# Modulated transformer layer with causal linear attention and a gated feed-forward

A Trainium2 kernel in raw Bass, and a series of changes to it. Each change is traced through the code, then its result is given.

The attention phase walks 16 groups of four 128-row tiles. `groups` unrolls the first and last two groups and runs the rest in a `Fori`, two groups a trip. Each engine has its own queue, and within a block every hand-over between queues is a counted semaphore. While group g goes through scores, masks, numerators, running state and output projection, the same queues project group g + 1 and normalise, transpose and split group g + 2 into `xt_hi` and `xt_lo`. `xf` shares the bytes of `z_relu`, and the transposes share PSUM banks with the projections (`pj`) and the denominators (`den_tp`). The feed-forward phase then reads `x_mid` and runs gate, up and down products in the same style.

## The inputs

The reference program's inputs, by name, type and shape:

~~~text
L0_attn_x: float32 [1, 8192, 512]
L0_attn_W_qkv: float32 [512, 1536]
L0_attn_b_qkv: float32 [1536]
L0_attn_W_out: float32 [512, 512]
L0_attn_b_out: float32 [512]
L0_ffn_w_gate: int32 [1536, 512]
L0_ffn_w_up: int32 [1536, 512]
L0_ffn_w_down: int32 [512, 1536]
L0_c: float32 [1, 512]
L0_wmod: float32 [512, 3072]
~~~

## The kernel

This version passes the check below. Parts that the changes do not touch are left out, as marked.

~~~python
from contextlib import ExitStack
import numpy as np
import concourse.bass as bass
from concourse import mybir
F32 = mybir.dt.float32
F32R = mybir.dt.float32r
I32 = mybir.dt.int32
ALU = mybir.AluOpType
ACT = mybir.ActivationFunctionType
AX = mybir.AxisListType
P = 128
L = 8192
D = 512
HID = 1536
E = 32
C = D // P
HB = HID // P
HPC = P // E
GT = 4
GN = GT * P
NG = L // GN
UNITS = 3 * C
EPS_LN = 1e-5
EPS_FEAT = 1e-4
EPS_DEN = 1e-6
Q_SCALE = float(E) ** -0.5
EXACT = 4096.0
SA, CA, SB, CB = range(4)
W_SCALE = float(np.float32(1.0 / 127.0))
def wait(eng, sem, value):
    if not isinstance(value, int) or value > 0:
        eng.wait_ge(sem, value)
def groups(eng, first, last, body):
    for g in range(first):
        body(g, g % 2)
    with eng.Fori(first // 2, last // 2) as pair:
        for parity in range(2):
            body(pair * 2 + parity, parity)
    for g in range(last, NG):
        body(g, g % 2)
def build(nc, x, w_qkv, b_qkv, b_cols, w_out, b_out, w_gate_t, w_up_t, w_down_t, c_vec, w_mod, out):
    top = ExitStack()
    with top:
        def sem(name):
            return top.enter_context(nc.semaphore(name))
        def sbuf(stack, name, shape, dt=F32):
            return stack.enter_context(nc.sbuf_tensor(name, shape, dt))
        def psum(stack, name, shape):
            return stack.enter_context(nc.psum_tensor(name, shape, F32))
        x_mid = nc.dram_tensor("x_mid", (L, D), F32, kind="Internal").ap()
# ... lines 51 to 73 left out
def setup(nc, sem, sbuf, psum, ident, gb_row, mod_col, half_neg, w_hi, w_lo, ga_row, gabo_row,
          bv_row, qk_bias, causal, head_diag, head_ones, w_qkv, b_qkv, b_cols, w_out, b_out, c_vec, w_mod):
    SAm, CAm, GAm, SBm, CBm, GBm = range(6)
    with ExitStack() as s:
# ... lines 78 to 94 left out
        with nc.Block() as block:
            @block.sync
            def _(sp):
                sp.dma_start(c_col[:, :], c_vec).then_inc(c_in, 16)
                for i, m in enumerate(order):
                    wait(sp, mod_mm, i - 1)
                    sp.dma_start(wm[:, i % 2, :, :],
                                 w_mod[:, m * D:(m + 1) * D].rearrange("(c p) n -> p c n", p=P)).then_inc(wm_in[m], 16)
            @block.gpsimd
            def _(pool):
                pool.memset(ident[:, :], 0.0).then_inc(pool_chain, 1)
                pool.memset(causal[:, :], 1.0).then_inc(pool_chain, 1)
                pool.wait_ge(pool_chain, 2)
# ... lines 108 to 112 left out
            def _(act):
# ... lines 114 to 120 left out
                act.wait_ge(c_in, 16)
                act.activation(c_exp[:, :], c_col[:, :], ACT.Exp, scale=-1.0).then_inc(c_neg_exp, 1)
                for k in range(C):
                    act.wait_ge(w_in[k], 32)
                    act.activation(w_hi[:, k, :], w_raw[:, k, :], ACT.Copy).then_inc(hi_done, 1)
            @block.vector
            def _(dve):
# ... lines 128 to 172 left out
            def _(pe):
                pe.wait_ge(c_ready, 1)
                for i, m in enumerate(order):
# ... lines 176 to 180 left out
                    else:
                        for c in range(C):
                            for k in range(C):
                                mm = pe.matmul(banks[:, i, c:c + 1], wm[:, i % 2, k, c * P:(c + 1) * P],
                                               c_col[:, k:k + 1], start=(k == 0), stop=(k == C - 1))
                    mm.then_inc(mod_mm, 1)
def ffn_pieces(w_gate_t, w_up_t, w_down_t):
    pieces = [w[k * P:(k + 1) * P, :] for w in (w_gate_t, w_up_t) for k in range(C)]
    return pieces + [w_down_t[k * 3 * P:(k + 1) * 3 * P, :].rearrange("(h p) n -> p h n", p=P) for k in range(C)]
def attention(nc, sem, sbuf, psum, ident, mod_col, half_neg, w_hi, w_lo, xt_hi, xt_lo, ga_row, gabo_row,
              bv_row, qk_bias, causal, head_diag, head_ones, wide, x, w_gate_t, w_up_t, w_down_t, x_mid):
    WQ, WK, WV, WO = 0, D, 2 * D, 3 * D
    with ExitStack() as s:
        xg = sbuf(s, "xg", [P, GT, D])
        stats = sbuf(s, "stats", [P, GT, 6])
        mean_var = sbuf(s, "mean_var", [P, GT, 2])
        var_eps = sbuf(s, "var_eps", [P, GT])
        rstd = sbuf(s, "rstd", [P, GT])
        z_exp = sbuf(s, "z_exp", [P, 2, GN])
        z_relu = sbuf(s, "z_relu", [P, 2, GN])
        xf = z_relu
        qt = [sbuf(s, f"qt{i}", [P, C, GN]) for i in range(2)]
        kt = [sbuf(s, f"kt{i}", [P, C, GN]) for i in range(2)]
        v = [sbuf(s, f"v{i}", [P, GT, D]) for i in range(2)]
        k_sum = sbuf(s, "k_sum", [P, C, GN])
        prod = sbuf(s, "prod", [P, GN])
        prod_hi = sbuf(s, "prod_hi", [P, GN], F32R)
        prod_lo = sbuf(s, "prod_lo", [P, GN], F32R)
        r_den = [sbuf(s, f"r_den{i}", [P, C, GN]) for i in range(2)]
        q_diag = sbuf(s, "q_diag", [P, C, HPC, P])
        probs = sbuf(s, "probs", [P, C, HPC * P])
        kv_diag = sbuf(s, "kv_diag", [P, C, P])
        k_tok = sbuf(s, "k_tok", [P, 2, D])
        a_t = sbuf(s, "a_t", [P, D])
        a_hi = sbuf(s, "a_hi", [P, D], F32R)
        a_lo = sbuf(s, "a_lo", [P, D], F32R)
        x_res = sbuf(s, "x_res", [P, 2, D])
        y = sbuf(s, "y", [P, 2, D])
        ones = sbuf(s, "ones_col", [P, 1])
        most = sbuf(s, "most", [P, 3 * C])
        beyond = sbuf(s, "beyond", [P, 1])
        pj = psum(s, "pj", [P, 2, 512])
        sc = psum(s, "sc", [P, 2, 512])
        num = psum(s, "num", [P, 512])
        state = psum(s, "state", [P, 512])
        den_tp = psum(s, "den_tp", [P, 512])
        kt_op = psum(s, "kt_op", [P, 512])
        turn_bank = [pj[:, 0, :], den_tp[:, :], pj[:, 1, :], den_tp[:, :]]
        init_done, pool_passed, dve_passed = sem("init_done"), sem("pool_passed"), sem("dve_passed")
        x_in, xr_in, y_out = sem("x_in"), [sem(f"xr_in{i}") for i in range(2)], [sem(f"y_out{i}") for i in range(2)]
        ln_chain, var_ready, rstd_ready, xn_ready = sem("ln_chain"), sem("var_ready"), sem("rstd_ready"), sem("xn_ready")
        xt_ps, xf_ready, xt_hi_done, xt_lo_done = sem("xt_ps"), sem("xf_ready"), sem("xt_hi_done"), sem("xt_lo_done")
        raw_in = [sem(f"raw_in{i}") for i in range(3)]
        ffn_w_ready, most_ready, beyond_ready, beyond_ps, wide_ready = (
            sem("ffn_w_ready"), sem("most_ready"), sem("beyond_ready"), sem("beyond_ps"), sem("wide_ready"))
        pj_ready, exp_ready, relu_ready, emin_ready, phi_ready = (sem("pj_ready"), sem("exp_ready"), sem("relu_ready"),
                                                                  sem("emin_ready"), sem("phi_ready"))
        v_ready, ksum_ready, prod_ready, prod_hi_ready, prod_lo_ready = (
            sem("v_ready"), sem("ksum_ready"), sem("prod_ready"), sem("prod_hi_ready"), sem("prod_lo_ready"))
        den_ps, den_ready, rden_ready = sem("den_ps"), sem("den_ready"), sem("rden_ready")
# ... lines 241 to 248 left out
        RAW = 3
        raw = [buf[:, :, :].rearrange("p c n -> p (c n)")[:, 0:HID].bitcast(I32) for buf in (qt[0], kt[0], v[0])]
        pieces = ffn_pieces(w_gate_t, w_up_t, w_down_t)
        def unit_of(u):
            return (u % 2, u // 2) if u < 2 * C else (2, u - 2 * C)
        block = s.enter_context(nc.Block())
        @block.sync
        def _(sp):
            def load_group(g):
                wait(sp, xt_ps, C * g)
                sp.dma_start(xg[:, :, :], x_groups[g, :, :, :] if isinstance(g, int) else
                             x_groups[bass.ds(g, 1), :, :, :].rearrange("a p t d -> (a p) t d")).then_inc(x_in, 16)
# ... lines 261 to 280 left out
            def group(g, parity):
                if not isinstance(g, int) or g + 2 < NG:
                    load_group(g + 2)
                elif g + 2 == NG:
                    sp.wait_ge(y_out[0], 16 * GT // 2)
                    sp.wait_ge(y_out[1], 16 * GT // 2)
                    sp.wait_ge(xt_ps, C * NG)
                    sp.dma_start(xg[:, :, :], mid_groups[0, :, :, :]).then_inc(x_in, 16)
                for t in range(GT):
                    tile = g * GT + t
                    load_residual(tile, t % 2)
                    if not isinstance(tile, int) or tile > 0:
                        store(tile - 1, (t + 1) % 2)
                    if isinstance(g, int) and g == NG - 1:
                        for i in range(3 * t, 3 * t + 3):
                            load_piece(i)
# ... lines 297 to 301 left out
        def _(pool):
# ... lines 303 to 305 left out
            def exp_part(g, n):
# ... lines 307 to 309 left out
                pool.tensor_scalar(z_exp[:, n % 2, :], z_exp[:, n % 2, :], 1.0, EPS_FEAT, ALU.min,
                                   ALU.add).then_inc(emin_ready, 1)
            def q_times_sum(g, parity, c):
                wait(pool, ksum_ready, g * C + c + 1)
                wait(pool, phi_ready, g * 2 * C + 2 * c + 2)
                wait(pool, prod_lo_ready, g * C + c)
                pool.tensor_tensor(out=prod[:, :], in0=k_sum[:, c, :], in1=qt[parity][:, c, :],
                                   op=ALU.mult).then_inc(prod_ready, 1)
            def prod_low(g, c):
                wait(pool, prod_hi_ready, g * C + c + 1)
# ... lines 320 to 325 left out
            def residual(tile, slot, uses):
                wait(pool, xr_in[slot], 16 * (uses + 1))
                pool.tensor_tensor(out=x_res[:, slot, :], in0=x_res[:, slot, :], in1=gabo_row[:, :],
                                   op=ALU.add).then_inc(xr_ready, 1)
                wait(pool, xr_ready, tile + 1)
                wait(pool, y_gated, tile + 1)
                pool.tensor_tensor(out=y[:, slot, :], in0=y[:, slot, :], in1=x_res[:, slot, :],
                                   op=ALU.add).then_inc(y_ready, 1)
            def last_residual(g, t):
                tile = g * GT + t - 1
# ... lines 336 to 344 left out
            def group(g, parity):
                ahead = not isinstance(g, int) or g + 1 < NG
                two_ahead = not isinstance(g, int) or g + 2 <= NG
                n = g + 1
                if ahead:
                    exp_part(n, 0)
                last_residual(g, 0)
                if ahead:
                    exp_part(n, 1)
                    q_times_sum(n, 1 - parity, 0)
                a_low(g * GT)
                if ahead:
                    exp_part(n, 2)
                    prod_low(n, 0)
                    exp_part(n, 3)
                    exp_part(n, 4)
                    q_times_sum(n, 1 - parity, 1)
                last_residual(g, 1)
                if ahead:
                    exp_part(n, 5)
                    prod_low(n, 1)
                a_low(g * GT + 1)
                if ahead:
                    exp_part(n, 6)
                    exp_part(n, 7)
                    q_times_sum(n, 1 - parity, 2)
                    prod_low(n, 2)
                if two_ahead:
                    rstd_of(g + 2)
                if ahead:
                    q_times_sum(n, 1 - parity, 3)
                last_residual(g, 2)
                if ahead:
                    prod_low(n, 3)
                a_low(g * GT + 2)
                last_residual(g, 3)
                a_low(g * GT + 3)
            groups(pool, 2, NG - 2, group)
            residual(NG * GT - 1, 1, NG * 2 - 1)
        @block.scalar
        def _(act):
            def xt_high(g, c):
                shift, scale = (SB, CB) if isinstance(g, int) and g == NG else (SA, CA)
                wait(act, xt_ps, g * C + c + 1)
                if c < 2:
                    wait(act, phi_ready, g * 2 * C)
                else:
                    wait(act, xt_lo_done, g * C + c - 1)
                act.activation(xf[:, c % 2, :], turn_bank[c], ACT.Identity, bias=mod_col[:, shift, c:c + 1],
                               scale=mod_col[:, scale, c:c + 1]).then_inc(xf_ready, 1)
                wait(act, xf_ready, g * C + c + 1)
                act.activation(xt_hi[:, c, :], xf[:, c % 2, :], ACT.Copy).then_inc(xt_hi_done, 1)
            def exp_relu(g, n):
                kind, c = unit_of(n)
                bias, scale = qk_bias[:, 1 - kind, c:c + 1], (1.0, Q_SCALE)[kind]
                wait(act, pj_ready, g * UNITS + n + 1)
                wait(act, phi_ready, g * 2 * C + n - 1)
                act.activation(z_exp[:, n % 2, :], pj[:, n % 2, :], ACT.Exp, bias=bias, scale=scale).then_inc(exp_ready, 1)
                act.activation(z_relu[:, n % 2, :], pj[:, n % 2, :], ACT.Relu, bias=bias, scale=scale).then_inc(relu_ready, 1)
            def prod_high(g, c):
                wait(act, prod_ready, g * C + c + 1)
                wait(act, den_ps, g * C + c)
                act.activation(prod_hi[:, :], prod[:, :], ACT.Copy).then_inc(prod_hi_ready, 1)
            def den_out(g, parity, c):
                wait(act, den_ps, g * C + c + 1)
                act.activation(r_den[parity][:, c, :], den_tp[:, :], ACT.Copy, bias=EPS_DEN).then_inc(den_ready, 1)
            def q_blocks(tile, g, parity, t):
                wait(act, phi_ready, (g + 1) * 2 * C)
                wait(act, sc_ready, tile * C)
                for h in range(HPC):
                    rows = slice(h * E, (h + 1) * E)
                    ins = act.activation(q_diag[rows, :, h, :], qt[parity][rows, :, t * P:(t + 1) * P], ACT.Copy)
                ins.then_inc(qdiag_ready, 1)
            def k_rows(tile, t):
                wait(act, kt_ps, tile + 1)
                wait(act, state_ready, tile - 1)
                act.activation(k_tok[:, t % 2, :], kt_op[:, :], ACT.Copy).then_inc(ktok_ready, 1)
            def a_high(tile):
                wait(act, a_ready, tile + 1)
                wait(act, op_ready, tile)
                act.activation(a_hi[:, :], a_t[:, :], ACT.Copy).then_inc(a_hi_ready, 1)
            def ffn_weights(t):
                for i in range(3 * t, min(3 * t + 3, 2 * C)):
                    act.wait_ge(raw_in[i % RAW], 16 * (i // RAW + 1))
                    if i == 0:
                        act.wait_ge(pj_ready, NG * UNITS)
                    act.activation((w_hi if i < C else w_lo)[:, i % C, 0:HID], raw[i % RAW],
                                   ACT.Copy).then_inc(ffn_w_ready, 1)
            act.wait_ge(init_done, 1)
            for c in range(C):
# ... lines 435 to 443 left out
            def group(g, parity):
# ... lines 445 to 472 left out
                    exp_relu(n, 7)
                    den_out(n, other, 1)
                    prod_high(n, 2)
                    den_out(n, other, 2)
                    prod_high(n, 3)
                k_rows(g * GT + 2, 2)
                q_blocks(g * GT + 3, g, parity, 3)
                a_high(g * GT + 2)
                if last:
                    ffn_weights(2)
                if ahead:
                    den_out(n, other, 3)
                if two_ahead:
                    xt_high(g + 2, 0)
                    xt_high(g + 2, 1)
                k_rows(g * GT + 3, 3)
                if ahead:
                    q_blocks(g * GT + 4, n, other, 0)
                a_high(g * GT + 3)
                if last:
                    ffn_weights(3)
                if two_ahead:
                    xt_high(g + 2, 2)
                    xt_high(g + 2, 3)
            groups(act, 2, NG - 2, group)
        @block.vector
        def _(dve):
            def norm_stats(g):
                wait(dve, x_in, 16 * (g + 1))
                for t in range(GT):
                    ins = dve.bn_stats(stats[:, t, :], xg[:, t, :])
                ins.then_inc(ln_chain, 1)
            def norm_var(g):
                wait(dve, ln_chain, 2 * g + 1)
                wait(dve, xn_ready, g)
                if not isinstance(g, int):
                    dve.sem_inc(dve_passed, 1)
                for t in range(GT):
                    ins = dve.bn_aggr(mean_var[:, t, :], stats[:, t, :])
                ins.then_inc(ln_chain, 1)
                wait(dve, ln_chain, 2 * g + 2)
                dve.tensor_scalar(var_eps[:, :], mean_var[:, :, 1], EPS_LN, None, ALU.add).then_inc(var_ready, 1)
            def norm_x(g):
                wait(dve, rstd_ready, g + 1)
                for t in range(GT):
                    ins = dve.tensor_scalar(xg[:, t, :], xg[:, t, :], mean_var[:, t, 0:1], rstd[:, t:t + 1],
                                            ALU.subtract, ALU.mult)
                ins.then_inc(xn_ready, 1)
            def xt_low(g, c):
                wait(dve, xt_hi_done, g * C + c + 1)
                dve.tensor_tensor(out=xt_lo[:, c, :], in0=xf[:, c % 2, :], in1=xt_hi[:, c, :].bitcast(F32),
                                  op=ALU.subtract).then_inc(xt_lo_done, 1)
            def feature(g, parity, n):
                kind, c = unit_of(n)
                to = (kt, qt)[kind][parity]
                wait(dve, emin_ready, g * 2 * C + n + 1)
                wait(dve, relu_ready, g * 2 * C + n + 1)
                dve.tensor_tensor(out=to[:, c, :], in0=z_exp[:, n % 2, :], in1=z_relu[:, n % 2, :],
                                  op=ALU.add).then_inc(phi_ready, 1)
                if kind == 0:
                    wait(dve, phi_ready, g * 2 * C + n + 1)
                    wait(dve, prod_ready, (g - 1) * C + c + 1)
                    first = isinstance(g, int) and g == 0
                    dve.tensor_tensor_scan(k_sum[:, c, :], to[:, c, :], to[:, c, :],
                                           0.0 if first else k_sum[:, c, GN - 1:GN],
                                           ALU.add, ALU.bypass).then_inc(ksum_ready, 1)
            def v_rows(g, parity, t):
                wait(dve, pj_ready, g * UNITS + 2 * C + t + 1)
                dve.tensor_tensor(out=v[parity][:, t, :], in0=pj[:, t % 2, :], in1=bv_row[:, :],
                                  op=ALU.add).then_inc(v_ready, 1)
            def recip(g, parity, c):
                wait(dve, den_ready, g * C + c + 1)
                dve.reciprocal(r_den[parity][:, c, :], r_den[parity][:, c, :]).then_inc(rden_ready, 1)
            def mask(tile, c):
                wait(dve, sc_ready, tile * C + c + 1)
                dve.tensor_tensor(out=probs[:, c, :].rearrange("p (h i) -> p h i", h=HPC),
                                  in0=sc[:, c % 2, :].rearrange("p (h i) -> p h i", h=HPC),
                                  in1=causal[:, :].rearrange("p (a i) -> p a i", a=1).broadcast_to([P, HPC, P]),
                                  op=ALU.mult).then_inc(probs_ready, 1)
            def divide(tile, g, parity, t):
                wait(dve, num_ready, tile + 1)
                wait(dve, rden_ready, (g + 1) * C)
                wait(dve, a_lo_ready, tile)
                dve.tensor_tensor(out=a_t[:, :].rearrange("p (c i) -> p c i", c=C),
                                  in0=num[:, :].rearrange("p (c i) -> p c i", c=C),
                                  in1=r_den[parity][:, :, t * P:(t + 1) * P], op=ALU.mult).then_inc(a_ready, 1)
            def state_out(tile):
                wait(dve, state_ready, tile + 1)
                dve.tensor_tensor(out=kv_diag[:, :, :], in0=state[:, :].rearrange("p (c f) -> p c f", c=C),
                                  in1=head_diag[:, :].rearrange("p (a f) -> p a f", a=1).broadcast_to([P, C, P]),
                                  op=ALU.mult).then_inc(kv_ready, 1)
            def gate_y(tile, slot, uses):
                wait(dve, op_ready, tile + 1)
                wait(dve, y_out[slot], 16 * uses)
                dve.tensor_tensor(out=y[:, slot, :], in0=kt_op[:, :], in1=ga_row[:, :],
                                  op=ALU.mult).then_inc(y_gated, 1)
            def gate_last(g, t):
                tile = g * GT + t - 1
                if not isinstance(tile, int) or tile >= 0:
                    gate_y(tile, (t + 1) % 2, g * 2 + (t - 1) // 2)
            def ffn_sizes(t):
                for i in range(3 * t, 3 * t + 3):
                    dve.wait_ge(raw_in[i % RAW], 16 * (i // RAW + 1))
                    dve.tensor_reduce(most[:, i:i + 1], raw[i % RAW], AX.X, ALU.max,
                                      apply_absolute_value=True).then_inc(most_ready, 1)
            dve.memset(ones[:, :], 1.0)
            dve.memset(q_diag[:, :, :, :], 0.0)
            dve.memset(kv_diag[:, :, :], 0.0).then_inc(init_done, 1)
            for g in range(2):
                norm_stats(g)
                norm_var(g)
                norm_x(g)
                if g == 0:
                    for c in range(C):
                        xt_low(0, c)
                    for n in range(2 * C):
                        feature(0, 0, n)
                    for t in range(GT):
                        v_rows(0, 0, t)
            recip(0, 0, 0)
            recip(0, 0, 1)
            for c in range(C):
                xt_low(1, c)
            def group(g, parity):
                ahead = not isinstance(g, int) or g + 1 < NG
                two_ahead = not isinstance(g, int) or g + 2 <= NG
                n = g + 1
                other = 1 - parity
                for t in range(GT):
                    tile = g * GT + t
                    mask(tile, 0)
                    mask(tile, 1)
                    if t == 0:
                        recip(g, parity, 2)
                    elif t == 2 and ahead:
                        recip(n, other, 1)
                    if ahead and t < 2:
                        feature(n, other, 4 * t)
                    elif ahead and t == 2:
                        v_rows(n, other, 0)
                    elif ahead and t == 3:
                        v_rows(n, other, 3)
                    gate_last(g, t)
                    mask(tile, 2)
                    mask(tile, 3)
                    if t == 0:
                        recip(g, parity, 3)
                    elif t == 1 and ahead:
                        recip(n, other, 0)
                    if ahead and t < 2:
                        feature(n, other, 4 * t + 1)
                    elif ahead and t == 2:
                        v_rows(n, other, 1)
                    elif two_ahead and t == 3:
                        xt_low(g + 2, 0)
                        xt_low(g + 2, 1)
                    if two_ahead and t == 1:
                        norm_stats(g + 2)
                    divide(tile, g, parity, t)
                    if ahead and t < 2:
                        feature(n, other, 4 * t + 2)
                    elif ahead and t == 2:
                        v_rows(n, other, 2)
                    elif two_ahead and t == 3:
                        xt_low(g + 2, 2)
                    state_out(tile)
                    if two_ahead and t == 1:
                        norm_var(g + 2)
                    if ahead and t < 2:
                        feature(n, other, 4 * t + 3)
                    elif two_ahead and t == 3:
                        xt_low(g + 2, 3)
                    if two_ahead and t == 2:
                        norm_x(g + 2)
                    if isinstance(g, int) and g == NG - 1:
                        ffn_sizes(t)
            groups(dve, 2, NG - 2, group)
            dve.wait_ge(most_ready, 3 * C)
            dve.tensor_reduce(beyond[:, :], most[:, :], AX.X, ALU.max).then_inc(beyond_ready, 1)
            dve.wait_ge(beyond_ready, 1)
            dve.tensor_scalar(beyond[:, :], beyond[:, :], EXACT, None, ALU.is_gt).then_inc(beyond_ready, 1)
            gate_y(NG * GT - 1, 1, NG * 2 - 1)
            dve.wait_ge(beyond_ps, 1)
            dve.tensor_scalar(wide[:, :], pj[0:1, 0, 0:1], 0.5, None, ALU.is_gt).then_inc(wide_ready, 1)
            dve.wait_ge(wide_ready, 1)
        @block.tensor
        def _(pe):
            def x_turn(g, c):
                wait(pe, xn_ready, g + 1)
                if c == 0:
                    wait(pe, v_ready, (g - 1) * C + 3)
                elif c == 1:
                    wait(pe, den_ready, g * C)
                elif c == 2:
                    wait(pe, v_ready, g * C)
                else:
                    wait(pe, xf_ready, g * C + 2)
                for t in range(GT):
                    mm = pe.transpose(turn_bank[c][:, t * P:(t + 1) * P], xg[:, t, c * P:(c + 1) * P], ident[:, :])
                mm.then_inc(xt_ps, 1)
            def project(g, u):
                kind, c = unit_of(u)
                if u == 0:
                    wait(pe, xt_lo_done, (g + 1) * C)
                if u < 2:
                    pass
                elif u < 2 * C + 2:
                    wait(pe, relu_ready, g * 2 * C + u - 1)
                else:
                    wait(pe, v_ready, g * C + u - 2 * C - 1)
                to = pj[:, u % 2, :]
                passes = [(hi_w, hi_x, k) for hi_w, hi_x in ((1, 1), (1, 0), (0, 1)) for k in range(C)]
                for i, (hi_w, hi_x, k) in enumerate(passes):
                    w = w_hi if hi_w else w_lo
                    xt = xt_hi if hi_x else xt_lo
                    if kind == 2:
                        mm = pe.matmul(to, xt[:, k, c * P:(c + 1) * P], w[:, k, WV:WV + D],
                                       start=(i == 0), stop=(i == len(passes) - 1))
                    else:
                        at = (WK, WQ)[kind] + c * P
                        mm = pe.matmul(to, w[:, k, at:at + P], xt[:, k, :],
                                       start=(i == 0), stop=(i == len(passes) - 1))
                mm.then_inc(pj_ready, 1)
            def denominators(g, c):
                wait(pe, prod_lo_ready, g * C + c + 1)
                if c == 0:
                    wait(pe, xf_ready, (g + 1) * C)
                else:
                    wait(pe, den_ready, g * C + c)
                pe.matmul(den_tp[:, :], head_ones[:, :], prod_hi[:, :], start=True, stop=False)
                pe.matmul(den_tp[:, :], head_ones[:, :], prod_lo[:, :], start=False, stop=True).then_inc(den_ps, 1)
            def scores(tile, parity, t, c):
                if c == 0:
                    wait(pe, qdiag_ready, tile + 1)
                wait(pe, probs_ready, tile * C + c - 1)
                pe.matmul(sc[:, c % 2, :], kt[parity][:, c, t * P:(t + 1) * P],
                          q_diag[:, c, :, :].rearrange("p h i -> p (h i)"), start=True, stop=True).then_inc(sc_ready, 1)
            def k_turn(tile, parity, t):
                wait(pe, y_gated, tile)
                for c in range(C):
                    mm = pe.transpose(kt_op[:, c * P:(c + 1) * P], kt[parity][:, c, t * P:(t + 1) * P], ident[:, :])
                mm.then_inc(kt_ps, 1)
            def numerators(tile, g, parity, t):
                wait(pe, kv_ready, tile)
                wait(pe, a_ready, tile)
                for c in range(C):
                    pe.matmul(num[:, c * P:(c + 1) * P], kv_diag[:, c, :], qt[parity][:, c, t * P:(t + 1) * P],
                              start=(c == 0), stop=False, skip_group_check=True)
                wait(pe, v_ready, g * C + t + 1)
                for c in range(C):
                    wait(pe, probs_ready, tile * C + c + 1)
                    for h in range(HPC):
                        f = c * P + h * E
                        mm = pe.matmul(num[h * E:(h + 1) * E, c * P:(c + 1) * P], v[parity][:, t, f:f + E],
                                       probs[:, c, h * P:(h + 1) * P], start=False, stop=(c == C - 1),
                                       skip_group_check=True)
                mm.then_inc(num_ready, 1)
            def add_state(tile, parity, t):
                wait(pe, ktok_ready, tile + 1)
                for c in range(C):
                    f = slice(c * P, (c + 1) * P)
                    mm = pe.matmul(state[:, f], k_tok[:, t % 2, f], v[parity][:, t, f], start=False, stop=False,
                                   skip_group_check=True)
                mm.then_inc(state_ready, 1)
            def out_project(tile):
                wait(pe, a_lo_ready, tile + 1)
                wait(pe, ktok_ready, tile + 1)
                passes = [(a, w, c) for a, w in ((a_hi, w_hi), (a_hi, w_lo), (a_lo, w_hi)) for c in range(C)]
                for i, (a, w, c) in enumerate(passes):
                    mm = pe.matmul(kt_op[:, :], a[:, c * P:(c + 1) * P], w[:, c, WO:WO + D],
                                   start=(i == 0), stop=(i == len(passes) - 1))
                mm.then_inc(op_ready, 1)
            pe.wait_ge(init_done, 1)
            pe.matmul(state[:, :], kv_diag[:, 0, :], q_diag[:, 0, :, :].rearrange("p h i -> p (h i)"),
# ... lines 747 to 751 left out
                if u >= 3 and u % 2:
                    if (u - 3) // 2 < C:
                        denominators(0, (u - 3) // 2)
            for c in range(C):
                x_turn(1, c)
            def group(g, parity):
                ahead = not isinstance(g, int) or g + 1 < NG
                two_ahead = not isinstance(g, int) or g + 2 <= NG
                n = g + 1
                for t in range(GT):
                    tile = g * GT + t
                    def fill(i):
                        if 4 * t + i < UNITS - 1 and ahead:
                            project(n, 4 * t + i)
                        elif t == 3:
                            if i == 0 and ahead:
                                project(n, UNITS - 1)
                            if two_ahead:
                                for c in ((), (0, 1), (2,), (3,))[i]:
                                    x_turn(g + 2, c)
                    scores(tile, parity, t, 0)
                    scores(tile, parity, t, 1)
                    fill(0)
                    if t == 1 and ahead:
                        denominators(n, 0)
                    if not isinstance(tile, int) or tile > 0:
                        out_project(tile - 1)
                    scores(tile, parity, t, 2)
                    scores(tile, parity, t, 3)
                    fill(1)
                    if t == 2 and ahead:
                        denominators(n, 2)
                    k_turn(tile, parity, t)
                    numerators(tile, g, parity, t)
                    fill(2)
                    if t == 1 and ahead:
                        denominators(n, 1)
                    add_state(tile, parity, t)
                    fill(3)
                    if t == 2 and ahead:
                        denominators(n, 3)
            groups(pe, 2, NG - 2, group)
            out_project(NG * GT - 1)
            pe.wait_ge(beyond_ready, 2)
            pe.matmul(pj[0:1, 0, 0:1], beyond[:, :], ones[:, :], start=True, stop=True).then_inc(beyond_ps, 1)
def feed_forward(nc, sem, sbuf, psum, ident, mod_col, half_neg, w_hi, w_lo, xt_hi0, xt_lo0, wide, gb_row,
                 w_gate_t, w_up_t, w_down_t, x_mid, out):
    with ExitStack() as s:
# ... lines 800 to 844 left out
            def group(g, parity):
                if isinstance(g, int) and g == 0:
                    pass
                elif not isinstance(g, int) or g + 1 < NG:
                    load(g + 1, 1 - parity)
                for t in range(GT):
                    tile = g * GT + t
                    wait(sp, y_ready, tile + 1)
                    sp.dma_start(out_tiles[tile, :, :] if isinstance(tile, int) else
                                 out_tiles[bass.ds(tile, 1), :, :].rearrange("a p d -> (a p) d"),
                                 y[:, t % 2, :]).then_inc(y_out[t % 2], 16)
# ... lines 856 to 859 left out
        def _(pool):
# ... lines 861 to 867 left out
            def group(g, parity):
                for j in range(HB):
                    h_low(g, j)
                    if j == 1 and (not isinstance(g, int) or g + 1 < NG):
                        rstd_of(g + 1)
                if isinstance(g, int) and g == 0:
                    pool.wait_ge(x_in[0], 16)
                for t in range(GT):
                    wait(pool, y_gated, g * GT + t + 1)
                    pool.tensor_tensor(out=y[:, t % 2, :], in0=y[:, t % 2, :], in1=xg[parity][:, t, :],
                                       op=ALU.add).then_inc(y_ready, 1)
            groups(pool, 2, NG - 2, group)
        def words(act, src, to, done):
            act.dma_start(h[:, 0, :].bitcast(I32), src).then_inc(int_in, 16)
            act.wait_ge(int_in, 16 * (done + 1))
            act.activation(gate[:, 0, :], h[:, 0, :].bitcast(I32), ACT.Copy).then_inc(word_ready, 1)
            act.wait_ge(word_ready, done + 1)
            act.dma_start(to.bitcast(F32), gate[:, 0, :]).then_inc(w_moved, 16)
            act.wait_ge(w_moved, 16 * (done + 1))
        @block.scalar
        def _(act):
            def xt_high(g, parity, c):
                wait(act, xt_ps, (g - 1) * C + c + 1)
                wait(act, xt_lo_done, (g - 1) * C + c - 1)
                act.activation(xf[:, c % 2, :], tp[:, c % 2, :], ACT.Identity, bias=mod_col[:, SB, c:c + 1],
                               scale=mod_col[:, CB, c:c + 1]).then_inc(xf_ready, 1)
                wait(act, xf_ready, (g - 1) * C + c + 1)
                act.activation(xt_hi[parity][:, c, :], xf[:, c % 2, :], ACT.Copy).then_inc(xt_hi_done, 1)
            flag = act.value_load(wide[0:1, 0:1])
            with act.If(flag > 0):
# ... lines 898 to 916 left out
            def group(g, parity):
                for j in range(HB):
                    n = g * HB + j
                    wait(act, gate_ps, n + 1)
                    wait(act, h_ready, n - 1)
                    act.activation(gate[:, j % 2, :], gu[:, 2 * (j % 2), :], ACT.Silu,
                                   scale=W_SCALE).then_inc(gate_ready, 1)
                    wait(act, h_ready, n + 1)
                    act.activation(h_hi[:, j, :], h[:, j % 2, :], ACT.Copy).then_inc(h_hi_ready, 1)
                    if j >= 4 and j < 8 and (not isinstance(g, int) or g + 1 < NG):
                        xt_high(g + 1, 1 - parity, j - 4)
# ... lines 928 to 930 left out
            def norm_stats(g, parity):
                wait(dve, x_in[parity], 16 * (g // 2 + 1) if isinstance(g, int) else g * 8 + (16 - 8 * parity))
                wait(dve, ln_chain, 2 * (g - 1))
                for t in range(GT):
                    ins = dve.bn_stats(stats[:, t, :], xg[parity][:, t, :])
                ins.then_inc(ln_chain, 1)
                wait(dve, ln_chain, 2 * (g - 1) + 1)
                wait(dve, xn_ready, g - 1)
                if not isinstance(g, int):
                    dve.sem_inc(dve_passed, 1)
                for t in range(GT):
                    ins = dve.bn_aggr(mean_var[:, t, :], stats[:, t, :])
                ins.then_inc(ln_chain, 1)
                wait(dve, ln_chain, 2 * g)
                dve.tensor_scalar(var_eps[:, :], mean_var[:, :, 1], EPS_LN, None, ALU.add).then_inc(var_ready, 1)
            def norm_x(g, parity):
                wait(dve, rstd_ready, g)
                wait(dve, xt_ps, (g - 1) * C)
                for t in range(GT):
                    ins = dve.tensor_scalar(xn[:, t, :], xg[parity][:, t, :], mean_var[:, t, 0:1], rstd[:, t:t + 1],
                                            ALU.subtract, ALU.mult)
                ins.then_inc(xn_ready, 1)
            def xt_low(g, parity, c):
                wait(dve, xt_hi_done, (g - 1) * C + c + 1)
                dve.tensor_tensor(out=xt_lo[parity][:, c, :], in0=xf[:, c % 2, :], in1=xt_hi[parity][:, c, :].bitcast(F32),
                                  op=ALU.subtract).then_inc(xt_lo_done, 1)
            def group(g, parity):
                ahead = not isinstance(g, int) or g + 1 < NG
                for j in range(HB):
                    n = g * HB + j
                    wait(dve, up_ps, n + 1)
                    wait(dve, gate_ready, n + 1)
                    wait(dve, h_lo_ready, n - 1)
                    dve.tensor_tensor(out=h[:, j % 2, :], in0=gu[:, 2 * (j % 2) + 1, :], in1=gate[:, j % 2, :],
                                      op=ALU.mult).then_inc(h_ready, 1)
                    if ahead and j == 0:
                        norm_stats(g + 1, 1 - parity)
                    if ahead and j == 2:
                        norm_x(g + 1, 1 - parity)
                    if ahead and 4 <= j < 8:
                        xt_low(g + 1, 1 - parity, j - 4)
                for t in range(GT):
                    wait(dve, dn_ps, g * GT + t + 1)
                    wait(dve, y_out[t % 2], g * 32 + 16 * (t // 2))
                    dve.tensor_tensor(out=y[:, t % 2, :], in0=dn[:, t % 2, :], in1=gb_row[:, :],
                                      op=ALU.mult).then_inc(y_gated, 1)
# ... lines 977 to 979 left out
            def x_turn(g, c):
                wait(pe, xn_ready, g)
                wait(pe, xf_ready, (g - 1) * C + c - 1)
                for t in range(GT):
                    mm = pe.transpose(tp[:, c % 2, t * P:(t + 1) * P], xn[:, t, c * P:(c + 1) * P], ident[:, :])
                mm.then_inc(xt_ps, 1)
# ... lines 986 to 1005 left out
                def group(g, parity):
                    wait(pe, xt_lo_done, g * C)
                    for j in range(HB):
                        n = g * HB + j
                        wait(pe, gate_ready, n - 1)
                        hidden(g, parity, j, wg, 2 * (j % 2), gate_ps)
                        wait(pe, h_ready, n - 1)
                        hidden(g, parity, j, wu, 2 * (j % 2) + 1, up_ps)
                        if 4 <= j < 8 and (not isinstance(g, int) or g + 1 < NG):
                            x_turn(g + 1, j - 4)
                    for t in range(GT):
                        down(g, t)
# ... lines 1018 to 1024 left out
_INS = ["L0_attn_x", "L0_attn_W_qkv", "L0_attn_b_qkv", "L0_attn_W_out", "L0_attn_b_out",
        "L0_ffn_w_gate", "L0_ffn_w_up", "L0_ffn_w_down", "L0_c", "L0_wmod"]
_TURNED = ("L0_ffn_w_gate", "L0_ffn_w_up", "L0_ffn_w_down", "L0_c")
def kernel(**inputs):
# ... lines 1029 to 1032 left out
    for name in _INS:
# ... lines 1034 to 1039 left out
        for label, a in layouts:
            arrays[label] = np.ascontiguousarray(a)
            args.append(nc.dram_tensor(label, a.shape, mybir.dt.from_np(a.dtype), kind="ExternalInput").ap())
    out = nc.dram_tensor("out", (1, L, D), F32, kind="ExternalOutput").ap()
# ... lines 1044 to 1047 left out
~~~

## The check

Each version is built for the chip and then run in the instruction-level simulator with its race detector on. The run must end, and the outputs must be finite and agree with the reference within bounds. A version can fail by a data race (a PSUM bank conflict among them), a semaphore race, a deadlock, NaN or inf, wrong values, a read of memory that it has not written, or a refusal by the build. The simulator fills memory that was never written with NaN and refuses most reads of bytes that still belong to an earlier tile.

## Change 1, to the kernel above

~~~diff
--- before.py
+++ after.py
@@ -196,9 +196,9 @@
         mean_var = sbuf(s, "mean_var", [P, GT, 2])
         var_eps = sbuf(s, "var_eps", [P, GT])
         rstd = sbuf(s, "rstd", [P, GT])
+        xf = sbuf(s, "xf", [P, GN])
         z_exp = sbuf(s, "z_exp", [P, 2, GN])
         z_relu = sbuf(s, "z_relu", [P, 2, GN])
-        xf = z_relu
         qt = [sbuf(s, f"qt{i}", [P, C, GN]) for i in range(2)]
         kt = [sbuf(s, f"kt{i}", [P, C, GN]) for i in range(2)]
         v = [sbuf(s, f"v{i}", [P, GT, D]) for i in range(2)]
@@ -225,7 +225,6 @@
         state = psum(s, "state", [P, 512])
         den_tp = psum(s, "den_tp", [P, 512])
         kt_op = psum(s, "kt_op", [P, 512])
-        turn_bank = [pj[:, 0, :], den_tp[:, :], pj[:, 1, :], den_tp[:, :]]
         init_done, pool_passed, dve_passed = sem("init_done"), sem("pool_passed"), sem("dve_passed")
         x_in, xr_in, y_out = sem("x_in"), [sem(f"xr_in{i}") for i in range(2)], [sem(f"y_out{i}") for i in range(2)]
         ln_chain, var_ready, rstd_ready, xn_ready = sem("ln_chain"), sem("var_ready"), sem("rstd_ready"), sem("xn_ready")
@@ -386,14 +385,11 @@
             def xt_high(g, c):
                 shift, scale = (SB, CB) if isinstance(g, int) and g == NG else (SA, CA)
                 wait(act, xt_ps, g * C + c + 1)
-                if c < 2:
-                    wait(act, phi_ready, g * 2 * C)
-                else:
-                    wait(act, xt_lo_done, g * C + c - 1)
-                act.activation(xf[:, c % 2, :], turn_bank[c], ACT.Identity, bias=mod_col[:, shift, c:c + 1],
+                wait(act, xt_lo_done, g * C + c)
+                act.activation(xf[:, :], den_tp[:, :], ACT.Identity, bias=mod_col[:, shift, c:c + 1],
                                scale=mod_col[:, scale, c:c + 1]).then_inc(xf_ready, 1)
                 wait(act, xf_ready, g * C + c + 1)
-                act.activation(xt_hi[:, c, :], xf[:, c % 2, :], ACT.Copy).then_inc(xt_hi_done, 1)
+                act.activation(xt_hi[:, c, :], xf[:, :], ACT.Copy).then_inc(xt_hi_done, 1)
             def exp_relu(g, n):
                 kind, c = unit_of(n)
                 bias, scale = qk_bias[:, 1 - kind, c:c + 1], (1.0, Q_SCALE)[kind]
@@ -520,7 +516,7 @@
                 ins.then_inc(xn_ready, 1)
             def xt_low(g, c):
                 wait(dve, xt_hi_done, g * C + c + 1)
-                dve.tensor_tensor(out=xt_lo[:, c, :], in0=xf[:, c % 2, :], in1=xt_hi[:, c, :].bitcast(F32),
+                dve.tensor_tensor(out=xt_lo[:, c, :], in0=xf[:, :], in1=xt_hi[:, c, :].bitcast(F32),
                                   op=ALU.subtract).then_inc(xt_lo_done, 1)
             def feature(g, parity, n):
                 kind, c = unit_of(n)
@@ -610,8 +606,8 @@
                         feature(n, other, 4 * t)
                     elif ahead and t == 2:
                         v_rows(n, other, 0)
-                    elif ahead and t == 3:
-                        v_rows(n, other, 3)
+                    elif two_ahead and t == 3:
+                        xt_low(g + 2, 0)
                     gate_last(g, t)
                     mask(tile, 2)
                     mask(tile, 3)
@@ -624,7 +620,6 @@
                     elif ahead and t == 2:
                         v_rows(n, other, 1)
                     elif two_ahead and t == 3:
-                        xt_low(g + 2, 0)
                         xt_low(g + 2, 1)
                     if two_ahead and t == 1:
                         norm_stats(g + 2)
@@ -640,6 +635,8 @@
                         norm_var(g + 2)
                     if ahead and t < 2:
                         feature(n, other, 4 * t + 3)
+                    elif ahead and t == 2:
+                        v_rows(n, other, 3)
                     elif two_ahead and t == 3:
                         xt_low(g + 2, 3)
                     if two_ahead and t == 2:
@@ -660,22 +657,18 @@
             def x_turn(g, c):
                 wait(pe, xn_ready, g + 1)
                 if c == 0:
-                    wait(pe, v_ready, (g - 1) * C + 3)
-                elif c == 1:
                     wait(pe, den_ready, g * C)
-                elif c == 2:
-                    wait(pe, v_ready, g * C)
                 else:
-                    wait(pe, xf_ready, g * C + 2)
-                for t in range(GT):
-                    mm = pe.transpose(turn_bank[c][:, t * P:(t + 1) * P], xg[:, t, c * P:(c + 1) * P], ident[:, :])
+                    wait(pe, xf_ready, g * C + c)
+                for t in range(GT):
+                    mm = pe.transpose(den_tp[:, t * P:(t + 1) * P], xg[:, t, c * P:(c + 1) * P], ident[:, :])
                 mm.then_inc(xt_ps, 1)
             def project(g, u):
                 kind, c = unit_of(u)
                 if u == 0:
                     wait(pe, xt_lo_done, (g + 1) * C)
                 if u < 2:
-                    pass
+                    wait(pe, v_ready, (g - 1) * C + u + 3)
                 elif u < 2 * C + 2:
                     wait(pe, relu_ready, g * 2 * C + u - 1)
                 else:
@@ -761,14 +754,10 @@
                 for t in range(GT):
                     tile = g * GT + t
                     def fill(i):
-                        if 4 * t + i < UNITS - 1 and ahead:
+                        if t < 3 and ahead:
                             project(n, 4 * t + i)
-                        elif t == 3:
-                            if i == 0 and ahead:
-                                project(n, UNITS - 1)
-                            if two_ahead:
-                                for c in ((), (0, 1), (2,), (3,))[i]:
-                                    x_turn(g + 2, c)
+                        elif t == 3 and two_ahead:
+                            x_turn(g + 2, i)
                     scores(tile, parity, t, 0)
                     scores(tile, parity, t, 1)
                     fill(0)
~~~

The change gives xf its own single buffer, sends every x_turn through den_tp instead of turn_bank, and moves the last project and v_rows of each group to t == 2. Two things are to be checked: whether every reader of den_tp finishes before x_turn or denominators writes it again, and whether the t == 3 order of x_turn, xt_high and xt_low lets every wait around xf be met.

Both writers of `den_tp` are on the tensor engine, and both readers, `xt_high` and `den_out`, on the scalar engine. `x_turn(g, 0)` waits for `den_ready` at `g * C`, so every earlier `den_out` has read; with c > 0 it waits for `xf_ready` at `g * C + c`, which the read in the previous `xt_high` raises. `denominators(g, 0)` waits for `xf_ready` at `(g + 1) * C`, the later ones for `den_ready` at `g * C + c`. Every write of the bank follows the last read. In `pj`, `project(g, u)` with u < 2 now waits for `v_ready` at `(g - 1) * C + u + 3`, which the last read of its bank raises.

`xt_high` waits for `xt_lo_done` at `g * C + c`, so the previous `xt_low`, and through `xt_hi_done` the copy before it, have left the single `xf`. At t == 3 the first `x_turn` precedes the `out_project` that `gate_last` needs, the second precedes `numerators`, the third precedes `add_state`. On the vector queue `xt_low` 0 stands before `gate_last`, 1 before `divide`, 2 before `state_out`, 3 after it. The third `xt_high` stands behind `a_high`, which that `divide` feeds. No circle forms.

Verdict: it passes the check.

Result: the version passed the check.

## Change 2, to the kernel above

This one passes the check and is taken as given; a later change starts from it.

~~~diff
--- before.py
+++ after.py
@@ -518,6 +518,15 @@
                     ins = dve.tensor_scalar(xg[:, t, :], xg[:, t, :], mean_var[:, t, 0:1], rstd[:, t:t + 1],
                                             ALU.subtract, ALU.mult)
                 ins.then_inc(xn_ready, 1)
+            def xt_full(g, c):
+                shift, scale = (SB, CB) if isinstance(g, int) and g == NG else (SA, CA)
+                wait(dve, xt_ps, g * C + c + 1)
+                if c < 2:
+                    wait(dve, phi_ready, g * 2 * C)
+                else:
+                    wait(dve, xt_lo_done, g * C + c - 1)
+                dve.tensor_scalar(xf[:, c % 2, :], turn_bank[c], mod_col[:, scale, c:c + 1],
+                                  mod_col[:, shift, c:c + 1], ALU.mult, ALU.add).then_inc(xf_ready, 1)
             def xt_low(g, c):
                 wait(dve, xt_hi_done, g * C + c + 1)
                 dve.tensor_tensor(out=xt_lo[:, c, :], in0=xf[:, c % 2, :], in1=xt_hi[:, c, :].bitcast(F32),
~~~

## Change 3, on top of change 2

~~~diff
--- before.py
+++ after.py
@@ -482,17 +482,17 @@
                     ffn_weights(2)
                 if ahead:
                     den_out(n, other, 3)
+                    q_blocks(g * GT + 4, n, other, 0)
                 if two_ahead:
                     xt_high(g + 2, 0)
                     xt_high(g + 2, 1)
                 k_rows(g * GT + 3, 3)
-                if ahead:
-                    q_blocks(g * GT + 4, n, other, 0)
+                if two_ahead:
+                    xt_high(g + 2, 2)
                 a_high(g * GT + 3)
                 if last:
                     ffn_weights(3)
                 if two_ahead:
-                    xt_high(g + 2, 2)
                     xt_high(g + 2, 3)
             groups(act, 2, NG - 2, group)
         @block.vector
@@ -531,6 +531,12 @@
                 wait(dve, xt_hi_done, g * C + c + 1)
                 dve.tensor_tensor(out=xt_lo[:, c, :], in0=xf[:, c % 2, :], in1=xt_hi[:, c, :].bitcast(F32),
                                   op=ALU.subtract).then_inc(xt_lo_done, 1)
+            def x_by_feature(g):
+                for c in range(C + 1):
+                    if c < C:
+                        xt_full(g, c)
+                    if c > 0:
+                        xt_low(g, c - 1)
             def feature(g, parity, n):
                 kind, c = unit_of(n)
                 to = (kt, qt)[kind][parity]
@@ -592,16 +598,15 @@
                 norm_var(g)
                 norm_x(g)
                 if g == 0:
-                    for c in range(C):
-                        xt_low(0, c)
+                    x_by_feature(0)
                     for n in range(2 * C):
                         feature(0, 0, n)
                     for t in range(GT):
                         v_rows(0, 0, t)
             recip(0, 0, 0)
             recip(0, 0, 1)
-            for c in range(C):
-                xt_low(1, c)
+            recip(0, 0, 2)
+            x_by_feature(1)
             def group(g, parity):
                 ahead = not isinstance(g, int) or g + 1 < NG
                 two_ahead = not isinstance(g, int) or g + 2 <= NG
@@ -612,43 +617,43 @@
                     mask(tile, 0)
                     mask(tile, 1)
                     if t == 0:
-                        recip(g, parity, 2)
-                    elif t == 2 and ahead:
-                        recip(n, other, 1)
-                    if ahead and t < 2:
-                        feature(n, other, 4 * t)
-                    elif ahead and t == 2:
-                        v_rows(n, other, 0)
-                    elif ahead and t == 3:
+                        recip(g, parity, 3)
+                    elif ahead and t < 3:
+                        feature(n, other, 4 * t - 1)
+                        if t == 2:
+                            recip(n, other, 0)
+                    elif ahead:
+                        recip(n, other, 2)
                         v_rows(n, other, 3)
                     gate_last(g, t)
                     mask(tile, 2)
                     mask(tile, 3)
-                    if t == 0:
-                        recip(g, parity, 3)
-                    elif t == 1 and ahead:
-                        recip(n, other, 0)
                     if ahead and t < 2:
+                        feature(n, other, 4 * t)
+                        if two_ahead and t == 1:
+                            norm_stats(g + 2)
                         feature(n, other, 4 * t + 1)
                     elif ahead and t == 2:
+                        v_rows(n, other, 0)
                         v_rows(n, other, 1)
+                        recip(n, other, 1)
                     elif two_ahead and t == 3:
+                        xt_full(g + 2, 0)
+                        xt_full(g + 2, 1)
                         xt_low(g + 2, 0)
+                        xt_full(g + 2, 2)
                         xt_low(g + 2, 1)
-                    if two_ahead and t == 1:
-                        norm_stats(g + 2)
                     divide(tile, g, parity, t)
-                    if ahead and t < 2:
-                        feature(n, other, 4 * t + 2)
-                    elif ahead and t == 2:
-                        v_rows(n, other, 2)
-                    elif two_ahead and t == 3:
+                    if two_ahead and t == 3:
+                        xt_full(g + 2, 3)
                         xt_low(g + 2, 2)
                     state_out(tile)
                     if two_ahead and t == 1:
                         norm_var(g + 2)
                     if ahead and t < 2:
-                        feature(n, other, 4 * t + 3)
+                        feature(n, other, 4 * t + 2)
+                    elif ahead and t == 2:
+                        v_rows(n, other, 2)
                     elif two_ahead and t == 3:
                         xt_low(g + 2, 3)
                     if two_ahead and t == 2:
@@ -776,7 +781,7 @@
                             if i == 0 and ahead:
                                 project(n, UNITS - 1)
                             if two_ahead:
-                                for c in ((), (0, 1), (2,), (3,))[i]:
+                                for c in ((), (0, 1, 2), (3,), ())[i]:
                                     x_turn(g + 2, c)
                     scores(tile, parity, t, 0)
                     scores(tile, parity, t, 1)
~~~

The change calls xt_full from the vector engine, directly and through x_by_feature, and reorders feature, recip, v_rows, q_blocks, xt_high and x_turn. Two things are to be checked: whether each xf[:, c % 2, :] has a single writer for each g and c, or writers that semaphores order, and whether xf_ready rises at the rate that the waits in xt_high, x_turn and denominators assume.

`xt_high` still writes `xf[:, c % 2, :]`, and `xt_full` now writes the same slot for the same g and c. `x_by_feature(0)` calls `xt_full(0, 0)`, and the `xt_low(0, 0)` behind it needs the `xt_hi_done` 1 that `xt_high(0, 0)` raises, so both run. Both wait for `xt_ps` 1 and neither for the other: two unordered writers.

`xf_ready` rises by 8 for a group instead of 4, so `x_turn(0, 3)`, which waits for 2, can be released by the two writers of c = 0 alone.

The first fault lies at the source. `turn_bank[0]` is `pj[:, 0, :]`, one 2 KiB bank, and after `xt_ps` 1 both engines are free to read it at once. The Trainium skill's page "PSUM — Partial Sum Buffer" states that two engines on one bank and quadrant collide, reads against reads included, and that colliding reads mostly get wrong data. Each instruction reads its source before it writes, so this conflict precedes the double write of `xf`.

Verdict: it fails with a data race.

Result: the version failed with a data race.

~~~text
PsumBankConflict: PSUM bank conflict (core 0): Activation READ(pj) and the earlier DVE READ(pj) both use PSUM bank 0, partitions 0-31, and nothing orders them: the earlier instruction is DVE instruction #55 and engine Activation is only synchronized with DVE instructions through #54. Two engines may not access one 2048-byte PSUM bank within the same 32-partition quadrant at the same time, reads included and whether or not their bytes overlap (here partitions 0-127 on DVE and 0-127 on Activation): the bank is one single-ported RAM per partition and the hardware does not arbitrate. On trn2 the NEFF runs to completion and NRT reports TRAINIUM_NC_ERROR_TYPE_PSUM_COLLISION (NRT_EXEC_COMPLETED_WITH_ERR, code 1004), a colliding read can return corrupted data and a colliding Activation or DVE write is mostly dropped; measured for every pairing of a PE write, an Activation read or write and a DVE read or write in one block, clean across quadrants and across banks. Order the two with a semaphore wait, or put them on different banks. (neuron-cc's scheduler fences such pairs, in a pass concourse does not run; Tile serializes the accesses to each PSUM bank.)
[cut]
~~~

## Change 4, on top of change 1

~~~diff
--- before.py
+++ after.py
@@ -606,8 +606,8 @@
                         feature(n, other, 4 * t)
                     elif ahead and t == 2:
                         v_rows(n, other, 0)
-                    elif two_ahead and t == 3:
-                        xt_low(g + 2, 0)
+                    elif ahead and t == 3:
+                        v_rows(n, other, 3)
                     gate_last(g, t)
                     mask(tile, 2)
                     mask(tile, 3)
~~~

The change replaces xt_low(g + 2, 0) with v_rows(n, other, 3) in the vector engine's first t == 3 branch. Two things are to be checked: whether xt_low runs for every c of group g + 2, so that xt_lo_done reaches what xt_high and project wait for, and whether v_ready rises by exactly C for each group, as project and numerators count it.

The t == 3 branches now call `xt_low` for c = 1, 2 and 3 only. The calls for groups 0 and 1 leave `xt_lo_done` at 8. In group 0 `xt_high(2, 1)` waits for 9, and `xt_low(2, 1)` waits for the `xt_hi_done` 10 that `xt_high(2, 1)` raises, so neither can go. On the vector queue that stall lies behind `mask(tile, 3)`; the new call stands ahead of it and is met first.

`v_rows(n, other, 3)` still runs at t == 2 as well, so `v_ready` rises by 5. In group 0 both calls write row 3 of `v[1]`, and both wait only for `pj_ready` 24. `project(1, 11)` raises that after `v_ready` 6, which is `v_rows(1, 1, 1)`. The masks between the calls depend on masks older still. Nothing confirms the first write before the second: a data race on `v[1]`. The second write carries the same sums, so it breaks only the detector's rule; the missing `xt_low` would stall a chip.

Verdict: it fails with a data race.

Result: the version failed with a data race.

~~~text
RaceCondition: Single-core race (core 0)
WRITE(v1) without proper synchronization with prior op WRITE(v1) which is DVE instruction #142, but this WRITE is only synchronized with DVE instructions through #138.
Prior Instruction I-2153 : DVE TensorTensor wait:S[pj_ready]>=24 out=[dt.float32@v1_set+1536:[[2048, 128], [1, 512]]] in=[dt.float32@pj_set+512:[[1024, 128], [1, 512]], dt.float32@bv_row_set:[[512, 128], [1, 512]]] op=AluOpType.add  update:S[v_ready]++1
Current Instruction I-2164 : DVE TensorTensor wait:S[pj_ready]>=24 out=[dt.float32@v1_set+1536:[[2048, 128], [1, 512]]] in=[dt.float32@pj_set+512:[[1024, 128], [1, 512]], dt.float32@bv_row_set:[[512, 128], [1, 512]]] op=AluOpType.add  update:S[v_ready]++1
~~~
